# A change to a kernel

A Trainium2 kernel in Tile. Each change is traced through the code before it is run; then its result is given, and at the end why.

## The reference

~~~python
import numpy as np
import jax
import jax.numpy as jnp
def _softmax(x, axis=-1):
    return jax.nn.softmax(x, axis=axis)
def _gelu(x):
    return jax.nn.gelu(x, approximate=True)
def _silu(x):
    return jax.nn.silu(x)
def _sigmoid(x):
    return jax.nn.sigmoid(x)
def _layernorm(x, axis=-1, eps=1e-5):
    m = jnp.mean(x, axis=axis, keepdims=True)
    v = jnp.var(x, axis=axis, keepdims=True)
    return (x - m) / jnp.sqrt(v + eps)
def _scatter_add(tgt, idx, src, axis=0):
    return tgt.at[idx].add(src)
def _segment_sum(src, seg, n):
    return jax.ops.segment_sum(src, seg, n)
kernel_name = 'mk_adj_seq_d1_adj_256_870abe'
def setup_inputs(seed: int = 0):
    np.random.seed(seed)
    _w = jnp.asarray
    def _rec_inputs():
        import jax
        import jax.numpy as jnp
        _gk = jax.random.key(seed)
        x = -9.806e-05 + 1 * jax.random.normal(jax.random.fold_in(_gk, 1), (16, 1024, 256), jnp.float32)
        _a = jax.random.bernoulli(jax.random.fold_in(_gk, 2), 0.00390625, (1024, 1024))
        _a = jnp.logical_or(_a, jnp.swapaxes(_a, -1, -2))
        _a = jnp.logical_or(_a, jnp.eye(1024, dtype=bool))
        _af = _a.astype(jnp.float32)
        _af = _af * jax.random.uniform(jax.random.fold_in(_gk, 3), (1024, 1024), jnp.float32, 0.05, 0.189921)
        adj = _af
        return x, adj
    x, adj = _rec_inputs()
    def _L0_gnn_setup():
        import jax, jax.numpy as jnp
        import numpy as np
        B, C, D = (16, 128, 256)
        key = jax.random.key(seed)
        ks = jax.random.split(key, 12)
        s = 0.05
        return {'h_t': jax.random.normal(ks[0], (B, C, D), jnp.float32), 'A_a': jax.random.normal(ks[1], (C, C), jnp.float32) * s, 'A_m': jax.random.normal(ks[2], (C, C), jnp.float32) * s, 'W1': jax.random.normal(ks[3], (2 * D, D), jnp.float32) * s, 'b1': jax.random.normal(ks[4], (D,), jnp.float32) * s, 'W2': jax.random.normal(ks[5], (D, 1), jnp.float32) * s, 'b2': jax.random.normal(ks[6], (1,), jnp.float32) * s, 'Wa': jax.random.normal(ks[7], (D, D), jnp.float32) * s, 'ba': jax.random.normal(ks[8], (D,), jnp.float32) * s, 'Wm': jax.random.normal(ks[9], (D, D), jnp.float32) * s, 'bm': jax.random.normal(ks[10], (D,), jnp.float32) * s, 'beta1': jnp.float32(1.0), 'beta2': jnp.float32(1.0), 'beta3': jnp.float32(1.0)}
    _L0_gnn_all = _L0_gnn_setup()
    _L0_gnn_in = {k: v for k, v in _L0_gnn_all.items() if k in ('W1', 'b1', 'W2', 'b2', 'Wa', 'ba', 'Wm', 'bm', 'beta1', 'beta2', 'beta3', )}
    del _L0_gnn_all
    return {
        "x": x,
        "adj": adj,
        "L0_gnn_W1": _L0_gnn_in["W1"],
        "L0_gnn_b1": _L0_gnn_in["b1"],
        "L0_gnn_W2": _L0_gnn_in["W2"],
        "L0_gnn_b2": _L0_gnn_in["b2"],
        "L0_gnn_Wa": _L0_gnn_in["Wa"],
        "L0_gnn_ba": _L0_gnn_in["ba"],
        "L0_gnn_Wm": _L0_gnn_in["Wm"],
        "L0_gnn_bm": _L0_gnn_in["bm"],
        "L0_gnn_beta1": _L0_gnn_in["beta1"],
        "L0_gnn_beta2": _L0_gnn_in["beta2"],
        "L0_gnn_beta3": _L0_gnn_in["beta3"],
    }
def reference(x, adj, L0_gnn_W1, L0_gnn_b1, L0_gnn_W2, L0_gnn_b2, L0_gnn_Wa, L0_gnn_ba, L0_gnn_Wm, L0_gnn_bm, L0_gnn_beta1, L0_gnn_beta2, L0_gnn_beta3):
    import jax
    import jax.numpy as jnp
    def _L0_gnn_ref(h_t, A_a, A_m, W1, b1, W2, b2, Wa, ba, Wm, bm, beta1, beta2, beta3):
        import jax, jax.numpy as jnp
        import numpy as np
        B, C, D = (16, 128, 256)
        d = h_t.shape[-1]
        pre_u = jnp.einsum('bud,dk->buk', h_t, W1[:d])
        pre_v = jnp.einsum('bvd,dk->bvk', h_t, W1[d:])
        hidden = jax.nn.relu(pre_u[:, :, None, :] + pre_v[:, None, :, :] + b1)
        S = jax.nn.sigmoid(jnp.einsum('buvk,ko->buvo', hidden, W2)[..., 0] + b2[0])
        a_t = jnp.einsum('buv,bud->bvd', S * A_a, h_t)
        m_t = jnp.einsum('uv,bud->bvd', A_m, h_t) * h_t
        z_t = beta1 * h_t + beta2 * (jnp.einsum('bvd,de->bve', a_t, Wa) + ba) + beta3 * (jnp.einsum('bvd,de->bve', m_t, Wm) + bm)
        return z_t
    x = _L0_gnn_ref(x, adj, adj, L0_gnn_W1, L0_gnn_b1, L0_gnn_W2, L0_gnn_b2, L0_gnn_Wa, L0_gnn_ba, L0_gnn_Wm, L0_gnn_bm, L0_gnn_beta1, L0_gnn_beta2, L0_gnn_beta3)
    return x
~~~

## The kernel

This version passes the check below. Parts that the changes do not touch are left out, as marked.

~~~python
from contextlib import ExitStack
import concourse.bass as bass
import concourse.tile as tile
from concourse import bass_isa, mybir
from concourse._compat import with_exitstack
FP = mybir.dt.float32
FR = mybir.dt.float32r
I32 = mybir.dt.int32
AF = mybir.ActivationFunctionType
ALU = mybir.AluOpType
AX = mybir.AxisListType
P = 128
@with_exitstack
def kernel_body(
    ctx: ExitStack,
    tc: tile.TileContext,
    x: bass.AP,
    xT: bass.AP,
    adj: bass.AP,
    adjT: bass.AP,
    W1: bass.AP,
    b1: bass.AP,
# ... lines 23 to 32 left out
):
    nc = tc.nc
    B, N, D = x.shape
    NT = N // P
    DC = D // P
    GB = 4
    NG = B // GB
    GD = GB * D
    W = 64
    NW = P // W
    TW = 5
    E = TW * P
    S = 24
    U = W // 2
    Q = 4
    V = W // Q
    QUARTERS = [[0], [0, 1], [1, 2], [2, 3], [3]]
    RC = 5 + S
    BIG = float(N * N)
    assert D == 256 and DC == 2 and NW == 2 and S % 8 == 0 and TW == Q + 1
    const = ctx.enter_context(tc.tile_pool(name="const", bufs=1))
    dram = ctx.enter_context(tc.tile_pool(name="dram", bufs=1, space=bass.MemoryType.DRAM))
    table = [dram.tile([N, 2 * GD], FP, name=f"table{g}") for g in range(NG)]
    adj_flat = adjT.rearrange("v (u one) -> (v u) one", one=1)
    x_rows = x.rearrange("b n d -> n b d")
    xT_rows = xT.rearrange("b (c p) n -> p (b c) n", p=P)
    def load_rows(src, n, name, engine=nc.scalar):
        t = const.tile([P, n], FP, name=name)
        engine.dma_start(t, bass.AP(tensor=src.tensor, offset=src.offset, ap=[[0, P], [1, n]]))
        return t
    def load_weights(src, name, engine=nc.scalar):
        t = const.tile([P, DC, D], FP, name=name)
        engine.dma_start(t, src.rearrange("(c p) k -> p c k", p=P))
        return t
# ... lines 67 to 70 left out
    b2_b = load_rows(b2, 1, "b2_b")
    def fixed(shape, name, dt=FP):
        return const.tile(shape, dt, name=name)
# ... lines 74 to 91 left out
    MID = TW // 2
# ... lines 93 to 117 left out
    ahead = sums[:, 0].rearrange("p w q v -> p (w q) v")
# ... lines 119 to 122 left out
    def of(q, n=1):
        return hv[:, :, q:q + n, :].to_broadcast([P, NW, n, V])
# ... lines 125 to 139 left out
    nc.vector.tensor_scalar(edge, inw, 0.0, None, ALU.is_equal)
    def spread(parts, v):
        nc.vector.tensor_copy(parts, v)
        nc.vector.tensor_tensor(parts[W:], v[W:], parts[W:].bitcast(FP), ALU.subtract)
        nc.vector.tensor_scalar(parts, parts.bitcast(FP), edge, None, ALU.mult)
    b1_p = fixed([P, D], "b1_p", FR)
    bias_p = fixed([P, D], "bias_p", FR)
    uidx = const.tile([P, NT * NW, TW], I32, name="uidx")
    vidx = const.tile([P, NT * NW, TW], I32, name="vidx")
    val = const.tile([P, NT * NW, TW], FP, name="val")
    onehot = const.tile([P, NT * NW, 2 * Q, V], mybir.dt.bfloat16, name="onehot")
    whose = const.tile([P, NT * NW, E], mybir.dt.uint8, name="whose")
    thr = const.tile([P, NT], FP, name="thr")
    rest = const.tile([P, NT], FP, name="rest")
    nc.gpsimd.memset(val, 0.0)
    turns = const.tile([P, NT + 1], I32, name="turns")
    main = ctx.enter_context(ExitStack())
    gat = main.enter_context(tc.tile_pool(name="gat", bufs=1))
    one = main.enter_context(tc.tile_pool(name="one", bufs=1))
    big = main.enter_context(tc.tile_pool(name="big", bufs=2))
    hts = main.enter_context(tc.tile_pool(name="hts", bufs=NT + 2))
    hta = main.enter_context(tc.tile_pool(name="hta", bufs=2))
    wk = main.enter_context(tc.tile_pool(name="wk", bufs=3))
    psc = main.enter_context(tc.tile_pool(name="psc", bufs=2, space=bass.MemoryType.PSUM))
    psa = main.enter_context(tc.tile_pool(name="psa", bufs=1, space=bass.MemoryType.PSUM))
    psm = main.enter_context(tc.tile_pool(name="psm", bufs=2, space=bass.MemoryType.PSUM))
    def small(name):
        return psm.tile([P, 512], FP, name="misc")
    def aside(vt):
        return psc.tile([P, GD], FP, name="pc") if vt < EARLY - 1 else small("pl")
    NF = 7
    EARLY = 4
    fetched = []
    for i in range(NF):
        fetched.append(gat.tile([P, 2 * GD], FP, name=f"fetched{i}"))
    def lists(vt):
        key = fetched[vt + 1][:, :N] if vt < EARLY else big.tile([P, N], FP, name="key", bufs=1)
        (nc.sync if 2 <= vt < EARLY else nc.gpsimd).dma_start(key, adjT[vt * P:(vt + 1) * P, :])
        yield "load"
        R = wk.tile([P, RC], FP, name="R", bufs=4)
        top = R[:, 5:5 + S]
        count = wk.tile([P, 1], FP, name="count", bufs=4)
        unread = one.tile([P, N], mybir.dt.uint8, name="unread")
        for c in range(0, N, N if vt < EARLY else N // 2):
            c = slice(c, c + (N if vt < EARLY else N // 2))
            nc.vector.scalar_tensor_tensor(key[:, c], key[:, c], 0.0, ukey[:, c], ALU.not_equal, ALU.mult)
            yield "op"
        yield "slot"
        nc.scalar.activation(unread, key, AF.Sign, accum_out=count)
        yield "cut"
        cand = wk.tile([P, N // P, 8], FP, name="cand", bufs=2)
        for c in range(N // P):
            nc.vector.max(cand[:, c, :], key[:, c * P:(c + 1) * P])
            if c < N // P - 1:
                yield "op"
        yield "cut"
        cut = wk.tile([P, 1], FP, name="cut", bufs=2)
        nc.vector.tensor_reduce(cut, cand[:, :, 7], AX.X, ALU.max)
        yield "op"
        keys = cand.rearrange("p c e -> p (c e)")
        nc.vector.scalar_tensor_tensor(keys, keys, cut, keys, ALU.is_ge, ALU.mult)
        yield "op"
        for s in range(0, S, 8):
            nc.vector.max(top[:, s:s + 8], keys)
            yield "op"
            if s + 8 < S:
                nc.vector.scalar_tensor_tensor(keys, keys, top[:, s + 7:s + 8], keys, ALU.is_lt, ALU.mult)
                yield "op"
        used = wk.tile([P, S], FP, name="used", bufs=4)
        nc.vector.tensor_scalar(used, top, 0.0, None, ALU.is_gt, ALU.add, accum_out=R[:, 0:1])
        yield "op"
        nc.vector.tensor_scalar(R[:, 2:3], row, float(N), float(vt * P * N), ALU.mult, ALU.add)
# ... lines 212 to 217 left out
        for i in range(4):
            nc.tensor.matmul(pw[:, i:i + 1], sums[:, i].rearrange("p w q v -> p (w q v)"), R[:, 0:1],
                             start=True, stop=True)
        yield "wait"
        first = R[:, 1:2]
        from_ = wk.tile([P, 1], FP, name="from", bufs=4)
        nc.vector.tensor_scalar(from_, pw[:, 1:2], base, low_, ALU.add, ALU.max)
        yield "op"
        nc.vector.scalar_tensor_tensor(first, from_, high_, pw[:, 0:1], ALU.min, ALU.add)
        yield "op"
        nc.vector.tensor_scalar(from_, pw[:, 2:3], second_, since, ALU.add, ALU.max)
        yield "op"
        nc.vector.tensor_tensor(from_, pw[:, 3:4], from_, ALU.max)
        yield "op"
        held = wk.tile([P, 1], FP, name="held", bufs=4)
        nc.vector.tensor_scalar(held, first, -1.0, until, ALU.mult, ALU.add)
        yield "op"
        nc.vector.tensor_scalar(held, held, 0.0, R[:, 0:1], ALU.max, ALU.min)
        yield "op"
        nc.vector.scalar_tensor_tensor(held, first, from_, held, ALU.is_ge, ALU.mult)
        yield "op"
        nc.vector.tensor_tensor(R[:, 0:1], held, first, ALU.add)
        yield "op"
        nc.vector.tensor_tensor(rest[:, vt:vt + 1], count, held, ALU.subtract)
        yield "cut"
        mark = big.tile([P, E], FP, name="made", bufs=1)
        nc.vector.tensor_scalar(mark, slot, R[:, 0:1], None, ALU.is_lt)
        yield "op"
        none = wk.tile([P, 1], FP, name="none", bufs=4)
        nc.vector.tensor_scalar(none, held, 0.0, float(N + 1), ALU.is_equal, ALU.mult)
        yield "op"
        nc.vector.tensor_scalar(held, held, -1.0, None, ALU.add)
        yield "op"
        nc.vector.scalar_tensor_tensor(mark, slot, first, mark, ALU.is_ge, ALU.mult)
        yield "op"
        last = wk.tile([P, 1], FP, name="last", bufs=4)
        nc.vector.scalar_tensor_tensor(used, nth, held, top, ALU.is_equal, ALU.mult, accum_out=last)
        yield "op"
        nc.vector.tensor_tensor(thr[:, vt:vt + 1], last, none, ALU.add)
        yield "op"
        RR = wk.tile([P, NW, RC], FP, name="RR", bufs=2)
        few = wk.tile([P, E], mybir.dt.uint8, name="few", bufs=2)
        yield "slot"
        nc.scalar.copy(few, mark)
        for w, mine in enumerate((soon, late)):
            nc.vector.tensor_scalar(RR[:, w, :], R, mine, None, ALU.mult)
        yield "step"
        for w in range(NW):
            for h in range(2):
                (nc.gpsimd if vt < EARLY else nc.scalar).dma_start(whose[h * W:(h + 1) * W, vt * NW + w, :], few[w * W:(w + 1) * W])
        pe = aside(vt)
        for j in range(TW):
            nc.tensor.matmul(pe[:, j * NW * RC:(j + 1) * NW * RC], mark[:, j * P:(j + 1) * P],
                             RR.rearrange("p w r -> p (w r)"), start=True, stop=True)
        M = NW * TW
        L = wk.tile([P, M, RC], FP, name="L", bufs=2)
        nc.scalar.copy(L.rearrange("p (w j) r -> p w j r", w=NW),
                       pe[:, :M * RC].rearrange("p (j w r) -> p w j r", w=NW, r=RC))
        yield "wait"
        s_of = wk.tile([P, M], FP, name="s_of", bufs=2)
        nc.vector.tensor_tensor(s_of, slot_of.rearrange("p w j -> p (w j)"), L[:, :, 1], ALU.subtract)
        yield "op"
        eq = wk.tile([P, M, S], FP, name="eq", bufs=1)
        nc.vector.tensor_tensor(eq, nth.unsqueeze(1).to_broadcast([P, M, S]),
                                s_of.unsqueeze(2).to_broadcast([P, M, S]), ALU.is_equal)
        yield "op"
        nc.vector.tensor_tensor(eq, eq, L[:, :, 5:], ALU.mult)
        yield "op"
        k_of = wk.tile([P, M], FP, name="k_of", bufs=2)
        nc.vector.tensor_reduce(k_of, eq, AX.X, ALU.add)
        yield "op"
        sl = slice(vt * NW, (vt + 1) * NW)
        nc.vector.tensor_scalar(uidx[:, sl].rearrange("p w j -> p (w j)"), k_of, -1.0, float(N), ALU.mult, ALU.add)
        yield "op"
        nc.vector.tensor_tensor(k_of, L[:, :, 2], k_of, ALU.subtract)
        yield "op"
        nc.vector.scalar_tensor_tensor(k_of, L[:, :, 3], -BIG, k_of, ALU.mult, ALU.add)
# ... lines 295 to 307 left out
    wanted = []
    def fetch_val(n):
        for i, j in wanted[:n]:
            nc.gpsimd.indirect_dma_start(
                out=val[:, i, j:j + 1], out_offset=None, in_=adj_flat,
                in_offset=bass.IndirectOffsetOnAxis(ap=vidx[:, i, j:j + 1], axis=0),
                bounds_check=N * N - 1, oob_is_err=False)
        del wanted[:n]
    longest = const.tile([P, NT], FP, name="longest")
    def count_rest():
        most = const.tile([P, 1], FP, name="most")
        nc.vector.tensor_reduce(most, longest, AX.X, ALU.max)
        nc.vector.tensor_copy(turns[:, :NT], longest)
        nc.vector.tensor_copy(turns[:, NT:], most)
    due = {}
    def after(step, f):
        due.setdefault(step, []).append(f)
    FIRST = 6
    order = [(g, vt) for some in (range(FIRST), range(FIRST, NT)) for g in range(2) for vt in some]
# ... lines 327 to 330 left out
    def load_hT(k):
        g, nt = k
        hTs[k] = hta.tile([P, GB, DC, P], FP, name="hT_") if k in aside_ else hts.tile([P, GB, DC, P], FP, name="hT")
        nc.sync.dma_start(hTs[k].rearrange("p b c n -> p (b c) n"),
                          xT_rows[:, g * GB * DC:(g + 1) * GB * DC, nt * P:(nt + 1) * P])
    def copy_h(k, engine=nc.scalar):
        g, nt = k
        engine.dma_start(table[g][nt * P:(nt + 1) * P, GD:].rearrange("n (b d) -> n b d", b=GB),
                            x_rows[nt * P:(nt + 1) * P, g * GB:(g + 1) * GB, :])
    def half_product(p, hT, wt, h, begun):
        for bb in range(2):
            for i in range(DC):
                nc.tensor.matmul(p[:, bb * D:(bb + 1) * D], hT[:, 2 * h + bb, i, :], wt[:, i, :],
                                 start=(i == 0 and not begun), stop=(i == DC - 1), skip_group_check=begun)
    def add_row(p, parts):
        nc.tensor.matmul(p, unit, parts.unsqueeze(1).to_broadcast([P, 2, D]),
                         start=True, stop=False, skip_group_check=True)
    def rows(k, tab=None):
        g, nt = k
        tab = big.tile([P, GD], FP, name="tab", bufs=1) if tab is None else tab
        for h in range(2):
            step = yield
            c = slice(2 * h * D, (2 * h + 2) * D)
            p = small("p")
            half_product(p, hTs[k], w_u, h, False)
            nc.scalar.copy(tab[:, c], p)
            if h == 1 and k in again:
                del hTs[k]
        after(step + 1, lambda: nc.sync.dma_start(table[g][nt * P:(nt + 1) * P, :GD], tab))
    cuts = {}
    def halves(k):
        X = cuts[k] = big.tile([P, NW, GD], FR, name="X")
        low = one.tile([P, GD], FP, name="low")
# ... lines 364 to 378 left out
    main.enter_context(tc.manual_schedule(
        engines={engines.PE, engines.DVE, engines.Activation, engines.Pool, engines.SP}))
    def do(step):
        for f in due.pop(step, ()):
            f()
    def go(gen, step):
        try:
            gen.send(step)
        except StopIteration:
            pass
    T = TW * NW
    BS = NG * NT
    def where(n):
        k, s = divmod(n, T)
        w, j = divmod(s, TW)
        return k, *order[k], w, j
    def fetch(n):
        k, g, vt, w, j = where(n)
        nc.gpsimd.indirect_dma_start(
            out=fetched[n % NF], out_offset=None, in_=table[g],
            in_offset=bass.IndirectOffsetOnAxis(ap=uidx[:, vt * NW + w, j:j + 1], axis=0),
            bounds_check=N - 1, oob_is_err=False)
    def whole(pieces):
        return (said for said in pieces if said not in ("op", "slot"))
    made = [whole(lists(vt)) if vt < EARLY else lists(vt) for vt in range(NT)]
    turn = [(g, vt) for g in range(2) for vt in (*range(FIRST, NT), *range(FIRST))]
    tabs = [fetched[0][:, :GD], fetched[NF - 1][:, :GD], *(f[:, GD:] for f in fetched)]
# ... lines 406 to 411 left out
    COPIES = 2
# ... lines 413 to 417 left out
    piece = None
    parts = halves(0)
    for t, turns_ in enumerate(script):
        step = t - 100
# ... lines 422 to 442 left out
    do(len(script) - 100)
    def scale_late():
        nc.vector.tensor_scalar(ba_b, ba_b, be2, None, ALU.mult)
        nc.vector.scalar_tensor_tensor(bias, bias, be3, ba_b, ALU.mult, ALU.add)
        spread(bias_p, bias)
        nc.vector.tensor_scalar(w_a, w_a, be2, None, ALU.mult)
        nc.vector.tensor_scalar(w_m, w_m, be3, None, ALU.mult)
    ts, gates = {}, {}
    marks, pcs, accs, evs, hbs, LTs, lefts = {}, {}, {}, {}, {}, {}, {}
    def load_mark(q):
        marks[q] = big.tile([P, E], FR, name="mark")
        nc.scalar.copy(marks[q], whose[:, order[q // NW][1] * NW + q % NW, :])
    def expand(n):
        k, g, vt, w, j = where(n)
        pcs[n] = psc.tile([P, GD], FP, name="pc")
        for h in range(2):
            c = slice(2 * h * D, (2 * h + 2) * D)
            nc.tensor.matmul(pcs[n][:, c], marks[n // TW][:, j * P:(j + 1) * P], cuts[k][:, w, c],
                             start=True, stop=True)
    def left_adj(n):
        k, g, vt, w, j = where(n)
        i = vt * NW + w
        m = len(QUARTERS[j])
        o = max(2 * j - 1, 0)
        lefts[n] = wk.tile([P, 2, 2 * GB, V], FP, name="left")
        nc.scalar.activation(lefts[n][:, :m, 1::GB, :],
                             onehot[:, i, o:o + m, :].unsqueeze(2).to_broadcast([P, m, GB // 2, V]),
                             AF.Copy, scale=val[:, i, j:j + 1])
    running = []
    def piece_of(r, n):
        said = next(r[0], None)
        if said is None:
            running.remove(r)
        else:
            r[1:] = said not in ("slot", "step"), n + {"load": 4, "wait": 2, "slot": 1, "step": 1}.get(said, 0)
    def fill(n, gap=True):
        for r in running:
            if r[1] == gap and r[2] <= n:
                piece_of(r, n)
                break
    def add(n):
        ts[n] = t = fetched[n % NF][:, :GD]
        nc.vector.tensor_tensor(t, t, pcs.pop(n), ALU.add)
    def gate(n):
        t = ts.pop(n).rearrange("p (b d) -> p b d", b=GB)
        sc = wk.tile([P, GB], FP, name="sc")
        for b in range(GB):
            fill(n)
            nc.vector.scalar_tensor_tensor(t[:, b, :], t[:, b, :], 0.0, w2_b,
                                           ALU.max, ALU.mult, accum_out=sc[:, b:b + 1])
        gates[n] = wk.tile([P, 1, GB, 1], FP, name="gt")
        nc.scalar.activation(gates[n].rearrange("p i b j -> p (i b j)"), sc, AF.Sigmoid, bias=b2_b)
    def weigh(n):
        m = len(QUARTERS[n % TW])
        left = lefts[n]
        nc.gpsimd.tensor_tensor(left[:, :m, ::2, :], left[:, :m, 1:2, :].to_broadcast([P, m, GB, V]),
                                gates.pop(n).to_broadcast([P, m, GB, V]), ALU.mult)
    def aggregate(n):
        k, g, vt, w, j = where(n)
        left, f = lefts.pop(n), fetched[n % NF]
        for i, q in enumerate(QUARTERS[j]):
            h, r = divmod(q, 2)
            first = j == h * MID and r == 0
            if first:
                accs[h] = psa.tile([P, 2, D], FP, name=f"acc{h}")
            for b in range(GB):
                nc.tensor.matmul(accs[h][b * 2 * V:(b + 1) * 2 * V, r, :],
                                 left[:, i, 2 * b - b % 2:2 * b - b % 2 + 2].rearrange("p k v -> p (k v)"), f[:, GD + b * D:GD + (b + 1) * D],
                                 start=first, stop=(j == q + 1), skip_group_check=True)
    def half_end(n, q):
        evs[q] = one.tile([P, 2, D], FP, name=f"ev{q}")
        nc.scalar.copy(evs[q], accs.pop(q))
    def turn_over(k, w, q, step):
        if w == 0 and q == 0:
            LTs[k] = one.tile([P, GB, 2, DC, P], FP, name="LT")
        LT = LTs[k]
        pt = small("pt").rearrange("p (r k c v) -> p r k c v", r=2, c=DC, v=V)
        ev = evs.pop(q)
        for i in range(4):
            r, c = divmod(i, DC)
            nc.tensor.transpose(pt[:, r, :, c, :], ev[:, r, c * P:(c + 1) * P], ident)
        v = slice(w * W + q * U, w * W + (q + 1) * U)
        r = (w * W + q * U) // V
        nc.scalar.copy(LT.rearrange("p b k c (r v) -> p r (b k c) v", v=V)[:, r:r + 2],
                       pt.rearrange("p r k c v -> p r (k c) v"))
        apart = k == BS - 1 and w == NW - 1
        if not apart:
            if not q:
                return
            v = slice(w * W, (w + 1) * W)
        def times_h():
            m = LT.rearrange("p (b two) k c n -> p b (two k c) n", two=2)[:, :, DC:3 * DC, v]
            h = hTs[order[k]].rearrange("p (b two) c n -> p b (two c) n", two=2)[:, :, :, v]
            nc.vector.tensor_tensor(m, m, h, ALU.mult)
            if w == NW - 1 and q == 1:
                del hTs[order[k]]
        after(step + (1 if k == BS - 1 else 2), times_h)
    def block_end(k):
        g, vt = order[k]
        hb = hbs[k]
        for h in range(2):
            for i, wt in ((1, w_a), (0, w_m)):
                step = yield
                if i:
                    pz = small("pz")
                    add_row(pz, bias_p)
                for bb in range(2):
                    for c in range(DC):
                        nc.tensor.matmul(pz[:, bb * D:(bb + 1) * D], LTs[k][:, 2 * h + bb, i if bb else 1 - i, c, :], wt[:, c, :],
                                         start=False, stop=(i == 0 and c == DC - 1), skip_group_check=True)
            sl = slice(2 * h, 2 * h + 2)
            after(step + 1, lambda sl=sl, pz=pz: nc.vector.scalar_tensor_tensor(
                hb[:, sl], hb[:, sl], be1, pz.rearrange("p (b d) -> p b d", b=2), ALU.mult, ALU.add))
        after(step + 3, lambda: nc.sync.dma_start(
            out[g * GB:(g + 1) * GB, vt * P:(vt + 1) * P, :].rearrange("b p d -> p b d"), hb))
        del hbs[k], LTs[k]
    tails = [(0, W, 0), (0, W, 1), (W, U, 2), (W + U, U, 3)]
    def tail_rows(t, v, m, f):
        g, vt = order[BS - 1]
        for i in range(P // m):
            b = g * GB + i + (f * P // m if m == W else 0)
            yield hbs[BS - 1][i * m:(i + 1) * m, f, :], t[b, vt * P + v:vt * P + v + m, :]
    def tail(parts, step):
        LT, hb = LTs[BS - 1], hbs[BS - 1]
        v, m, f = parts[0]
        c = P // m
        pz = small("pz")
        n = len(parts) * D
        nc.tensor.matmul(pz[:, :n], unit, bias_p.unsqueeze(1).to_broadcast([P, len(parts), D]),
                         start=True, stop=False, skip_group_check=True)
        for i, wt in enumerate((w_m, w_a)):
            for r in range(len(parts)):
                for d in range(DC):
                    for b in range(c):
                        bb = r * c + b
                        nc.tensor.matmul(pz[b * m:(b + 1) * m, r * D:(r + 1) * D], LT[:, bb, i if bb % 2 else 1 - i, d, v:v + m],
                                         wt[:, d, :], start=False, stop=(i == 1 and d == DC - 1), skip_group_check=True)
            if i == 0:
                step = yield
        def add():
            z = hb[:, f:f + len(parts), :]
            nc.vector.scalar_tensor_tensor(z, z, be1, pz[:, :n].rearrange("p (r d) -> p r d", d=D), ALU.mult, ALU.add)
            for part in parts:
                for i, (z, o) in enumerate(tail_rows(out, *part)):
                    (nc.scalar if i % 2 else nc.sync).dma_start(o, z)
        after(step + 1, add)
    advance = {0: (3,), 2: (3,), 4: (3,)}
    start_list = dict(zip((0, 16, 48, 88), range(EARLY, NT)))
    loads, at = {}, {}
    def plan(blocks, ns):
        for k, (load, *pieces) in zip(blocks, ns):
            loads[load] = k
            at.update((n, k) for n in pieces)
    plan(turn[NT:], ((0, 5, 8), (6, 12, 15), (12, 18, 22), (17, 25, 28), (24, 32, 35), (31, 38, 42), (38, 45, 48),
                     (43, 50, 52)))
    plan([(2, vt) for vt in range(NT)], ((60 + 10 * i, 68 + 10 * i, 71 + 10 * i) for i in range(NT)))
    plan([(3, vt) for vt in range(NT)], ((141, 149, 151), (149, 158, 161), *((153 + 10 * i, 161 + 10 * i, 168 + 10 * i)
                                                                             for i in range(2, NT - 1)), (222, 230, 232)))
    plan(again, ((103,), (113,), (125,), (133,)))
    begun = set(turn[:NT])
    end = parts = piece = last = None
    load_mark(0)
    for n in range(2):
        expand(n)
    left_adj(0)
    total = BS * T
    add(0)
    for n in range(total + 2):
        k, s = divmod(n, T)
        if n + 2 < total:
            expand(n + 2)
        if 1 <= n <= total:
            weigh(n - 1)
        if n + 1 < total:
            add(n + 1)
        if 1 <= n <= total:
            aggregate(n - 1)
            fetch_val(2)
            if n - 1 + NF < total:
                fetch(n - 1 + NF)
            if n % TW in (0, MID + 1):
                half_end(n - 1, 0 if n % TW else 1)
        if n < total:
            gate(n)
            if n + 1 < total:
                left_adj(n + 1)
        if n % TW == 1 and n // TW + 1 < total // TW:
            load_mark(n // TW + 1)
        do(n)
        if n == 1:
            w_a = load_weights(Wa, "w_a", nc.sync)
            w_m = load_weights(Wm, "w_m", nc.sync)
            bias = load_rows(bm, D, "bias", nc.sync)
            ba_b = load_rows(ba, D, "ba_b", nc.sync)
            be1 = load_rows(beta1, 1, "be1", nc.sync)
            be2 = load_rows(beta2, 1, "be2", nc.sync)
            be3 = load_rows(beta3, 1, "be3", nc.sync)
            after(10, scale_late)
        if s == 0 and 0 < k < BS:
            hbs[k - 1] = big.tile([P, GB, D], FP, name="h_blk", bufs=1)
            g, vt = order[k - 1]
            nc.sync.dma_start(hbs[k - 1], x_rows[vt * P:(vt + 1) * P, g * GB:(g + 1) * GB, :])
        if n == total - 6:
            hbs[BS - 1] = hts.tile([P, GB, DC, P], FP, name="hT").rearrange("p b c n -> p b (c n)")
            for v, m, f in tails:
                for h, o in tail_rows(x, v, m, f):
                    nc.sync.dma_start(h, o)
        for i in advance.get(n, ()):
            next(made[i], None)
        if n in start_list:
            running.append([made[start_list[n]], True, n])
            piece_of(running[-1], n)
        fill(n, False)
        if (s == 1 and 0 < k < BS) or n == total:
            turn_over(k - 1, 1, 1, n)
        if s in (3, 4, 5, 6) and 0 < k < BS:
            if s == 3:
                end = block_end(k - 1)
                next(end)
            go(end, n)
        if s == 7 and k < BS:
            turn_over(k, 0, 0, n)
            turn_over(k, 0, 1, n)
        if s == 9 and k < BS:
            turn_over(k, 1, 0, n)
        if n == total - 2:
            end = tail(tails[:2], n)
            next(end)
        elif n == total - 1:
            go(end, n)
        elif n >= total:
            end = tail([tails[2 + n - total]], n)
# ... lines 675 to 689 left out
        if n in at:
            if at[n] != last:
                last = at[n]
                piece = rows(last)
                next(piece)
            go(piece, n)
        if n == 120:
            nc.gpsimd.partition_all_reduce(longest, rest, P, bass_isa.ReduceOp.max)
            after(n + 12, count_rest)
    do(total + 2)
    assert not due and not hTs and all(next(x, None) is None for x in made)
    main.close()
    any_left = nc.values_load(turns[0:1, NT:NT + 1], min_val=0, max_val=N,
                              skip_runtime_bounds_check_because="a count of at most N")
    with tc.If(any_left > 0):
        with ExitStack() as s2:
            fb = s2.enter_context(tc.tile_pool(name="fb", bufs=1))
            fw = s2.enter_context(tc.tile_pool(name="fw", bufs=2))
            fps = s2.enter_context(tc.tile_pool(name="fps", bufs=1, space=bass.MemoryType.PSUM))
            for vt in range(NT):
                hb = fb.tile([P, B, D], FP, name="fb_h")
                nc.sync.dma_start(hb, x_rows[vt * P:(vt + 1) * P, :, :])
                pvb = fb.tile([P, B, D], FP, name="fb_pv")
                for b in range(B):
                    hT = fw.tile([P, DC, P], FP, name="fb_hT")
                    nc.sync.dma_start(hT, xT_rows[:, b * DC:(b + 1) * DC, vt * P:(vt + 1) * P])
                    pp = fps.tile([P, D], FP, name="fb_pp")
# ... lines 717 to 719 left out
                adj_b = fb.tile([P, N], FP, name="fb_adj")
                nc.sync.dma_start(adj_b, adjT[vt * P:(vt + 1) * P, :])
                key = fb.tile([P, N], FP, name="fb_key")
                nc.vector.scalar_tensor_tensor(key, adj_b, 0.0, ukey, ALU.not_equal, ALU.mult)
                nc.vector.scalar_tensor_tensor(key, key, thr[:, vt:vt + 1], key, ALU.is_lt, ALU.mult)
                am = fb.tile([P, 2, B, D], FP, name="fb_am")
                nc.vector.memset(am, 0.0)
                f = fb.tile([P, 2 * GD], FP, name="fb_f")
# ... lines 728 to 730 left out
                with tc.For_i(0, n_turns, 1):
                    top = fw.tile([P, 8], FP, name="fb_top")
                    nc.vector.max(top, key)
                    idx = fw.tile([P, 1], I32, name="fb_idx")
                    nc.vector.tensor_scalar(idx, top[:, 0:1], -1.0, float(N), ALU.mult, ALU.add)
                    v1 = fw.tile([P, 1], FP, name="fb_val")
                    pick = fw.tile([P, N], FP, name="fb_pick", bufs=1)
# ... lines 738 to 740 left out
                    for g in range(NG):
# ... lines 742 to 745 left out
                        sc = fw.tile([P, GB], FP, name="fb_sc")
                        for b in range(GB):
                            hid = fw.tile([P, D], FP, name="fb_hid")
# ... lines 749 to 751 left out
                        wt = fw.tile([P, GB], FP, name="fb_wt")
# ... lines 753 to 764 left out
                for b in range(B):
                    pt = fps.tile([P, 2, DC, P], FP, name="fb_pt")
                    lt = fw.tile([P, 2, DC, P], FP, name="fb_lt")
# ... lines 768 to 771 left out
                    pz = fps.tile([P, D], FP, name="fb_pz")
# ... lines 773 to 778 left out
_W = ["W1", "b1", "W2", "b2", "Wa", "ba", "Wm", "bm", "beta1", "beta2", "beta3"]
_OUTS = [((16, 1024, 256), "float32")]
def kernel(**inputs):
# ... lines 782 to 793 left out
    for name, a in laid.items():
        a = _np.ascontiguousarray(a)
        arrays[f"in_{name}_dram"] = a
        args.append(nc.dram_tensor(f"in_{name}_dram", a.shape, _mybir.dt.from_np(a.dtype), kind="ExternalInput").ap())
    for i, (shape, dtype) in enumerate(_OUTS):
        dt = _mybir.dt.from_np(_np.dtype(dtype))
        args.append(nc.dram_tensor(f"out_{i}_dram", shape, dt, kind="ExternalOutput").ap())
# ... lines 801 to 805 left out
~~~

## The check

Each version is built for the chip and then run in the instruction-level simulator with its race detector on. The run must end, and the outputs must be finite and agree with the reference within bounds. A version can fail by a data race, a semaphore race, a deadlock, NaN or inf, wrong values, a read of memory that it has not written, or a refusal by the build. The simulator fills memory that was never written with NaN and refuses most reads of bytes that still belong to an earlier tile. Tile gives a tile its slot at its first write; tiles of one tag take their slots in the order in which the code first writes them, while other ready work may be reordered; a deadlock over slots is found when the kernel is built.

## Change 1, to the kernel above

~~~diff
--- before.py
+++ after.py
@@ -160,6 +160,9 @@
     hts = main.enter_context(tc.tile_pool(name="hts", bufs=NT + 2))
     hta = main.enter_context(tc.tile_pool(name="hta", bufs=2))
     wk = main.enter_context(tc.tile_pool(name="wk", bufs=3))
+    lst = ExitStack()
+    lists_done = lst.close
+    lst = lst.enter_context(tc.tile_pool(name="lst", bufs=1))
     psc = main.enter_context(tc.tile_pool(name="psc", bufs=2, space=bass.MemoryType.PSUM))
     psa = main.enter_context(tc.tile_pool(name="psa", bufs=1, space=bass.MemoryType.PSUM))
     psm = main.enter_context(tc.tile_pool(name="psm", bufs=2, space=bass.MemoryType.PSUM))
@@ -168,18 +171,19 @@
     def aside(vt):
         return psc.tile([P, GD], FP, name="pc") if vt < EARLY - 1 else small("pl")
     NF = 7
+    at_slot, free = {}, list(range(NF))
     EARLY = 4
     fetched = []
     for i in range(NF):
         fetched.append(gat.tile([P, 2 * GD], FP, name=f"fetched{i}"))
     def lists(vt):
-        key = fetched[vt + 1][:, :N] if vt < EARLY else big.tile([P, N], FP, name="key", bufs=1)
+        key = fetched[vt + 1][:, :N] if vt < EARLY else lst.tile([P, N], FP, name="key", bufs=1)
         (nc.sync if 2 <= vt < EARLY else nc.gpsimd).dma_start(key, adjT[vt * P:(vt + 1) * P, :])
         yield "load"
-        R = wk.tile([P, RC], FP, name="R", bufs=4)
+        R = lst.tile([P, RC], FP, name="R", bufs=4)
         top = R[:, 5:5 + S]
-        count = wk.tile([P, 1], FP, name="count", bufs=4)
-        unread = one.tile([P, N], mybir.dt.uint8, name="unread")
+        count = lst.tile([P, 1], FP, name="count", bufs=4)
+        unread = lst.tile([P, N], mybir.dt.uint8, name="unread")
         for c in range(0, N, N if vt < EARLY else N // 2):
             c = slice(c, c + (N if vt < EARLY else N // 2))
             nc.vector.scalar_tensor_tensor(key[:, c], key[:, c], 0.0, ukey[:, c], ALU.not_equal, ALU.mult)
@@ -187,13 +191,13 @@
         yield "slot"
         nc.scalar.activation(unread, key, AF.Sign, accum_out=count)
         yield "cut"
-        cand = wk.tile([P, N // P, 8], FP, name="cand", bufs=2)
+        cand = lst.tile([P, N // P, 8], FP, name="cand", bufs=2)
         for c in range(N // P):
             nc.vector.max(cand[:, c, :], key[:, c * P:(c + 1) * P])
             if c < N // P - 1:
                 yield "op"
         yield "cut"
-        cut = wk.tile([P, 1], FP, name="cut", bufs=2)
+        cut = lst.tile([P, 1], FP, name="cut", bufs=2)
         nc.vector.tensor_reduce(cut, cand[:, :, 7], AX.X, ALU.max)
         yield "op"
         keys = cand.rearrange("p c e -> p (c e)")
@@ -205,7 +209,7 @@
             if s + 8 < S:
                 nc.vector.scalar_tensor_tensor(keys, keys, top[:, s + 7:s + 8], keys, ALU.is_lt, ALU.mult)
                 yield "op"
-        used = wk.tile([P, S], FP, name="used", bufs=4)
+        used = lst.tile([P, S], FP, name="used", bufs=4)
         nc.vector.tensor_scalar(used, top, 0.0, None, ALU.is_gt, ALU.add, accum_out=R[:, 0:1])
         yield "op"
         nc.vector.tensor_scalar(R[:, 2:3], row, float(N), float(vt * P * N), ALU.mult, ALU.add)
@@ -220,7 +224,7 @@
                              start=True, stop=True)
         yield "wait"
         first = R[:, 1:2]
-        from_ = wk.tile([P, 1], FP, name="from", bufs=4)
+        from_ = lst.tile([P, 1], FP, name="from", bufs=4)
         nc.vector.tensor_scalar(from_, pw[:, 1:2], base, low_, ALU.add, ALU.max)
         yield "op"
         nc.vector.scalar_tensor_tensor(first, from_, high_, pw[:, 0:1], ALU.min, ALU.add)
@@ -229,7 +233,7 @@
         yield "op"
         nc.vector.tensor_tensor(from_, pw[:, 3:4], from_, ALU.max)
         yield "op"
-        held = wk.tile([P, 1], FP, name="held", bufs=4)
+        held = lst.tile([P, 1], FP, name="held", bufs=4)
         nc.vector.tensor_scalar(held, first, -1.0, until, ALU.mult, ALU.add)
         yield "op"
         nc.vector.tensor_scalar(held, held, 0.0, R[:, 0:1], ALU.max, ALU.min)
@@ -240,23 +244,23 @@
         yield "op"
         nc.vector.tensor_tensor(rest[:, vt:vt + 1], count, held, ALU.subtract)
         yield "cut"
-        mark = big.tile([P, E], FP, name="made", bufs=1)
+        mark = lst.tile([P, E], FP, name="made", bufs=1)
         nc.vector.tensor_scalar(mark, slot, R[:, 0:1], None, ALU.is_lt)
         yield "op"
-        none = wk.tile([P, 1], FP, name="none", bufs=4)
+        none = lst.tile([P, 1], FP, name="none", bufs=4)
         nc.vector.tensor_scalar(none, held, 0.0, float(N + 1), ALU.is_equal, ALU.mult)
         yield "op"
         nc.vector.tensor_scalar(held, held, -1.0, None, ALU.add)
         yield "op"
         nc.vector.scalar_tensor_tensor(mark, slot, first, mark, ALU.is_ge, ALU.mult)
         yield "op"
-        last = wk.tile([P, 1], FP, name="last", bufs=4)
+        last = lst.tile([P, 1], FP, name="last", bufs=4)
         nc.vector.scalar_tensor_tensor(used, nth, held, top, ALU.is_equal, ALU.mult, accum_out=last)
         yield "op"
         nc.vector.tensor_tensor(thr[:, vt:vt + 1], last, none, ALU.add)
         yield "op"
-        RR = wk.tile([P, NW, RC], FP, name="RR", bufs=2)
-        few = wk.tile([P, E], mybir.dt.uint8, name="few", bufs=2)
+        RR = lst.tile([P, NW, RC], FP, name="RR", bufs=2)
+        few = lst.tile([P, E], mybir.dt.uint8, name="few", bufs=2)
         yield "slot"
         nc.scalar.copy(few, mark)
         for w, mine in enumerate((soon, late)):
@@ -270,20 +274,20 @@
             nc.tensor.matmul(pe[:, j * NW * RC:(j + 1) * NW * RC], mark[:, j * P:(j + 1) * P],
                              RR.rearrange("p w r -> p (w r)"), start=True, stop=True)
         M = NW * TW
-        L = wk.tile([P, M, RC], FP, name="L", bufs=2)
+        L = lst.tile([P, M, RC], FP, name="L", bufs=2)
         nc.scalar.copy(L.rearrange("p (w j) r -> p w j r", w=NW),
                        pe[:, :M * RC].rearrange("p (j w r) -> p w j r", w=NW, r=RC))
         yield "wait"
-        s_of = wk.tile([P, M], FP, name="s_of", bufs=2)
+        s_of = lst.tile([P, M], FP, name="s_of", bufs=2)
         nc.vector.tensor_tensor(s_of, slot_of.rearrange("p w j -> p (w j)"), L[:, :, 1], ALU.subtract)
         yield "op"
-        eq = wk.tile([P, M, S], FP, name="eq", bufs=1)
+        eq = lst.tile([P, M, S], FP, name="eq", bufs=1)
         nc.vector.tensor_tensor(eq, nth.unsqueeze(1).to_broadcast([P, M, S]),
                                 s_of.unsqueeze(2).to_broadcast([P, M, S]), ALU.is_equal)
         yield "op"
         nc.vector.tensor_tensor(eq, eq, L[:, :, 5:], ALU.mult)
         yield "op"
-        k_of = wk.tile([P, M], FP, name="k_of", bufs=2)
+        k_of = lst.tile([P, M], FP, name="k_of", bufs=2)
         nc.vector.tensor_reduce(k_of, eq, AX.X, ALU.add)
         yield "op"
         sl = slice(vt * NW, (vt + 1) * NW)
@@ -394,8 +398,9 @@
         return k, *order[k], w, j
     def fetch(n):
         k, g, vt, w, j = where(n)
+        at_slot[n] = free.pop(0)
         nc.gpsimd.indirect_dma_start(
-            out=fetched[n % NF], out_offset=None, in_=table[g],
+            out=fetched[at_slot[n]], out_offset=None, in_=table[g],
             in_offset=bass.IndirectOffsetOnAxis(ap=uidx[:, vt * NW + w, j:j + 1], axis=0),
             bounds_check=N - 1, oob_is_err=False)
     def whole(pieces):
@@ -447,7 +452,6 @@
         spread(bias_p, bias)
         nc.vector.tensor_scalar(w_a, w_a, be2, None, ALU.mult)
         nc.vector.tensor_scalar(w_m, w_m, be3, None, ALU.mult)
-    ts, gates = {}, {}
     marks, pcs, accs, evs, hbs, LTs, lefts = {}, {}, {}, {}, {}, {}, {}
     def load_mark(q):
         marks[q] = big.tile([P, E], FR, name="mark")
@@ -464,7 +468,7 @@
         i = vt * NW + w
         m = len(QUARTERS[j])
         o = max(2 * j - 1, 0)
-        lefts[n] = wk.tile([P, 2, 2 * GB, V], FP, name="left")
+        lefts[n] = wk.tile([P, 2, 2 * GB - 1, V], FP, name="left", bufs=5)
         nc.scalar.activation(lefts[n][:, :m, 1::GB, :],
                              onehot[:, i, o:o + m, :].unsqueeze(2).to_broadcast([P, m, GB // 2, V]),
                              AF.Copy, scale=val[:, i, j:j + 1])
@@ -481,25 +485,24 @@
                 piece_of(r, n)
                 break
     def add(n):
-        ts[n] = t = fetched[n % NF][:, :GD]
+        t = fetched[at_slot[n]][:, :GD]
         nc.vector.tensor_tensor(t, t, pcs.pop(n), ALU.add)
     def gate(n):
-        t = ts.pop(n).rearrange("p (b d) -> p b d", b=GB)
+        m = len(QUARTERS[n % TW])
+        t = fetched[at_slot[n]][:, :GD].rearrange("p (b d) -> p b d", b=GB)
         sc = wk.tile([P, GB], FP, name="sc")
         for b in range(GB):
             fill(n)
             nc.vector.scalar_tensor_tensor(t[:, b, :], t[:, b, :], 0.0, w2_b,
                                            ALU.max, ALU.mult, accum_out=sc[:, b:b + 1])
-        gates[n] = wk.tile([P, 1, GB, 1], FP, name="gt")
-        nc.scalar.activation(gates[n].rearrange("p i b j -> p (i b j)"), sc, AF.Sigmoid, bias=b2_b)
-    def weigh(n):
-        m = len(QUARTERS[n % TW])
-        left = lefts[n]
-        nc.gpsimd.tensor_tensor(left[:, :m, ::2, :], left[:, :m, 1:2, :].to_broadcast([P, m, GB, V]),
-                                gates.pop(n).to_broadcast([P, m, GB, V]), ALU.mult)
+        gt = wk.tile([P, GB], FP, name="gt")
+        nc.scalar.activation(gt, sc, AF.Sigmoid, bias=b2_b)
+        for b in range(GB):
+            nc.scalar.activation(lefts[n][:, :m, 2 * b, :], lefts[n][:, :m, 1 + b // 2 * GB, :],
+                                 AF.Copy, scale=gt[:, b:b + 1])
     def aggregate(n):
         k, g, vt, w, j = where(n)
-        left, f = lefts.pop(n), fetched[n % NF]
+        left, f = lefts.pop(n), fetched[at_slot[n]]
         for i, q in enumerate(QUARTERS[j]):
             h, r = divmod(q, 2)
             first = j == h * MID and r == 0
@@ -536,7 +539,7 @@
             nc.vector.tensor_tensor(m, m, h, ALU.mult)
             if w == NW - 1 and q == 1:
                 del hTs[order[k]]
-        after(step + (1 if k == BS - 1 else 2), times_h)
+        after(step + (1 if k == BS - 1 or w else 2), times_h)
     def block_end(k):
         g, vt = order[k]
         hb = hbs[k]
@@ -553,7 +556,7 @@
             sl = slice(2 * h, 2 * h + 2)
             after(step + 1, lambda sl=sl, pz=pz: nc.vector.scalar_tensor_tensor(
                 hb[:, sl], hb[:, sl], be1, pz.rearrange("p (b d) -> p b d", b=2), ALU.mult, ALU.add))
-        after(step + 3, lambda: nc.sync.dma_start(
+        after(step + 2, lambda: nc.sync.dma_start(
             out[g * GB:(g + 1) * GB, vt * P:(vt + 1) * P, :].rearrange("b p d -> p b d"), hb))
         del hbs[k], LTs[k]
     tails = [(0, W, 0), (0, W, 1), (W, U, 2), (W + U, U, 3)]
@@ -597,74 +600,24 @@
                      (43, 50, 52)))
     plan([(2, vt) for vt in range(NT)], ((60 + 10 * i, 68 + 10 * i, 71 + 10 * i) for i in range(NT)))
     plan([(3, vt) for vt in range(NT)], ((141, 149, 151), (149, 158, 161), *((153 + 10 * i, 161 + 10 * i, 168 + 10 * i)
-                                                                             for i in range(2, NT - 1)), (222, 230, 232)))
+                                                                             for i in range(2, NT - 1)), (220, 228, 230)))
     plan(again, ((103,), (113,), (125,), (133,)))
     begun = set(turn[:NT])
     end = parts = piece = last = None
-    load_mark(0)
-    for n in range(2):
-        expand(n)
-    left_adj(0)
-    total = BS * T
-    add(0)
-    for n in range(total + 2):
-        k, s = divmod(n, T)
-        if n + 2 < total:
-            expand(n + 2)
-        if 1 <= n <= total:
-            weigh(n - 1)
-        if n + 1 < total:
-            add(n + 1)
-        if 1 <= n <= total:
-            aggregate(n - 1)
-            fetch_val(2)
-            if n - 1 + NF < total:
-                fetch(n - 1 + NF)
-            if n % TW in (0, MID + 1):
-                half_end(n - 1, 0 if n % TW else 1)
-        if n < total:
-            gate(n)
-            if n + 1 < total:
-                left_adj(n + 1)
-        if n % TW == 1 and n // TW + 1 < total // TW:
-            load_mark(n // TW + 1)
-        do(n)
-        if n == 1:
-            w_a = load_weights(Wa, "w_a", nc.sync)
-            w_m = load_weights(Wm, "w_m", nc.sync)
-            bias = load_rows(bm, D, "bias", nc.sync)
-            ba_b = load_rows(ba, D, "ba_b", nc.sync)
-            be1 = load_rows(beta1, 1, "be1", nc.sync)
-            be2 = load_rows(beta2, 1, "be2", nc.sync)
-            be3 = load_rows(beta3, 1, "be3", nc.sync)
-            after(10, scale_late)
-        if s == 0 and 0 < k < BS:
-            hbs[k - 1] = big.tile([P, GB, D], FP, name="h_blk", bufs=1)
-            g, vt = order[k - 1]
-            nc.sync.dma_start(hbs[k - 1], x_rows[vt * P:(vt + 1) * P, g * GB:(g + 1) * GB, :])
-        if n == total - 6:
-            hbs[BS - 1] = hts.tile([P, GB, DC, P], FP, name="hT").rearrange("p b c n -> p b (c n)")
-            for v, m, f in tails:
-                for h, o in tail_rows(x, v, m, f):
-                    nc.sync.dma_start(h, o)
-        for i in advance.get(n, ()):
-            next(made[i], None)
-        if n in start_list:
-            running.append([made[start_list[n]], True, n])
-            piece_of(running[-1], n)
-        fill(n, False)
-        if (s == 1 and 0 < k < BS) or n == total:
+    def products(n, k, s):
+        nonlocal end, parts, piece, last
+        if (s == 2 and 0 < k < BS) or n == total:
             turn_over(k - 1, 1, 1, n)
-        if s in (3, 4, 5, 6) and 0 < k < BS:
-            if s == 3:
+        if s in (4, 5, 6, 7) and 0 < k < BS:
+            if s == 4:
                 end = block_end(k - 1)
                 next(end)
             go(end, n)
-        if s == 7 and k < BS:
+        if s == (8 if n < total - T else 7) and k < BS:
             turn_over(k, 0, 0, n)
             turn_over(k, 0, 1, n)
-        if s == 9 and k < BS:
-            turn_over(k, 1, 0, n)
+        if (s == 0 and 0 < k < BS) or n == total - 1:
+            turn_over(k - (s == 0), 1, 0, n)
         if n == total - 2:
             end = tail(tails[:2], n)
             next(end)
@@ -693,6 +646,85 @@
                 piece = rows(last)
                 next(piece)
             go(piece, n)
+    load_mark(0)
+    for n in range(2):
+        expand(n)
+    left_adj(0)
+    total = BS * T
+    ROOM, MORE = 140, 1
+    ahead = NF
+    add(0)
+    def refill():
+        nonlocal ahead
+        while free and ahead < total:
+            fetch(ahead)
+            ahead += 1
+    def gather_in(n):
+        aggregate(n)
+        free.append(at_slot.pop(n))
+        fetch_val(2)
+        refill()
+        if (n + 1) % TW in (0, MID + 1):
+            half_end(n, 0 if (n + 1) % TW else 1)
+    done = 0
+    for n in range(total + 2):
+        k, s = divmod(n, T)
+        if n < total - 3:
+            last_in = n - 1 if n % 2 else done
+        else:
+            last_in = n
+        while done < min(last_in, total):
+            gather_in(done)
+            done += 1
+        if n % TW == 1 and n // TW + 1 < total // TW:
+            load_mark(n // TW + 1)
+        if n < 120:
+            if n + 2 < total:
+                expand(n + 2)
+            products(n, k, s)
+        if n + 1 < total:
+            add(n + 1)
+        if n < total:
+            gate(n)
+            if n + 1 < total:
+                left_adj(n + 1)
+        do(n)
+        if n >= 120 and n + 2 < total:
+            expand(n + 2)
+        if n == 1:
+            w_a = load_weights(Wa, "w_a", nc.sync)
+            w_m = load_weights(Wm, "w_m", nc.sync)
+            bias = load_rows(bm, D, "bias", nc.sync)
+            ba_b = load_rows(ba, D, "ba_b", nc.sync)
+            be1 = load_rows(beta1, 1, "be1", nc.sync)
+            be2 = load_rows(beta2, 1, "be2", nc.sync)
+            be3 = load_rows(beta3, 1, "be3", nc.sync)
+            after(10, scale_late)
+        if s == 0 and 0 < k < BS:
+            hbs[k - 1] = big.tile([P, GB, D], FP, name="h_blk", bufs=1)
+            g, vt = order[k - 1]
+            nc.sync.dma_start(hbs[k - 1], x_rows[vt * P:(vt + 1) * P, g * GB:(g + 1) * GB, :])
+        if n == total - 6:
+            hbs[BS - 1] = hts.tile([P, GB, DC, P], FP, name="hT").rearrange("p b c n -> p b (c n)")
+            for v, m, f in tails:
+                for h, o in tail_rows(x, v, m, f):
+                    nc.sync.dma_start(h, o)
+        for i in advance.get(n, ()):
+            next(made[i], None)
+        if n in start_list:
+            running.append([made[start_list[n]], True, n])
+            piece_of(running[-1], n)
+        fill(n, False)
+        if n >= 120:
+            products(n, k, s)
+        if n == ROOM:
+            assert not running and all(next(x, None) is None for x in made)
+            lists_done()
+            more = main.enter_context(tc.tile_pool(name="more", bufs=1))
+            for i in range(MORE):
+                free.append(len(fetched))
+                fetched.append(more.tile([P, 2 * GD], FP, name=f"fetched{len(fetched)}"))
+            refill()
         if n == 120:
             nc.gpsimd.partition_all_reduce(longest, rest, P, bass_isa.ReduceOp.max)
             after(n + 12, count_rest)
~~~

### Trace

1. The diff in order:
- New SBUF pool `lst` after `wk`; `lists_done` closes it.
- `at_slot`, `free` are added; `fetch`, `add`, `gate` and `aggregate` index `fetched` by `at_slot[n]`.
- `lists` takes its tiles from `lst`.
- `left` goes from `[P, 2, 8, V]` with 3 buffers to `[P, 2, 7, V]` with 5.
- `weigh` goes; `gate` now does four `nc.scalar.activation` multiplies into `lefts[n]`.
- `times_h` and the output DMA run one step earlier.
- The last row plan goes from `(222, 230, 232)` to `(220, 228, 230)`.
- The loop is reordered: `products`, `gather_in` in pairs, `refill`, and at `ROOM` = 140 `lst` closes and one `fetched` tile opens.

2. Seven columns in `left`: does any index reach column 7? `1::GB` gives columns 1 and 5. The gate writes 2*b = 0, 2, 4, 6, reading `1 + b // 2 * GB` = 1, 1, 5, 5. `aggregate` reads `2 * b - b % 2` plus two: 0:2, 1:3, 4:6, 5:7. Column 3 is neither written nor read. Every column that is read has a writer under the same `n`, since `left_adj(n)` is issued before `gate(n)`.

3. New ScalarE instructions: SBUF in and out, and `scale` is a `[P, 1]` slice of `gt`. The Trainium skill says an ACTIVATE may take scale as a per-partition pointer. It also warns that a same-engine read-after-write through such an operand is stale without a semaphore; all of these are ordinary tiles, so Tile draws the dependency from sigmoid to scale and emits the wait.

4. Slots of `left`: does the delayed aggregation use up five buffers? At odd n, `last_in = n - 1`: n=3 gathers 0 and 1, n=5 gathers 2 and 3. At n=4 `left_adj(5)` makes 2, 3, 4, 5 live; at n=6 it is 4 to 7. The slot of n+1 was held by n-4, which was aggregated in an earlier or the same iteration. Four live against five buffers, so no cycle here.

5. `fetched` slots: the first seven `fetch` calls are in left-out lines, and the old loop began at 7, so 0 to 6 were issued there. Each takes `free.pop(0)`. `gather_in(n)` returns the slot before `refill`, so `ahead` = done + 7. At n=4, done=2 and ahead=9; `add(5)` has its key. Tile's tracking of the tile orders the new gather after the matmuls that read it. Fetches come no earlier than before: at n=3, fetches 7 and 8 replace those of n=1 and 2. After 140 the extra tile gives done + 8: at n=155, fetches 160 and 161, where the old code fetched 160 at n=154.

6. Ends of halves: m=2 yields `ev0`, m=4 yields `ev1`; at s=7 done is past 6, so `turn_over(k, 0, 0)` and `(k, 0, 1)` find them. m=7 is gathered at s=9, used at the next s=0; m=9 is gathered at s=1, used at s=2. `times_h` falls at s=3 and `block_end` starts at s=4. The final block: n=319 has 317 and 318 gathered, n=320 gathers 319. These line up. The output DMA at s=9 follows the add at s=8, and the next `h_blk` opens at s=0.

7. PSUM `pc`, two buffers: `expand(n + 2)` follows `add(n)`, issued one iteration before. The slot is released in time on both sides of n=120.

8. Pool swap at n=140: `lst` is the last printed SBUF pool; its own tiles sum to more than 8 KiB (`key` 4096, `made` 2560, `few` 1280, `L` 2320 and others), so one 8192-byte tile fits. Are the lists finished? Block (0, 7) is position 13, n=130, and its gathers are issued by about 125, so the lists should be done before 140; the lines that drive this are partly left out (lists, kernel).

9. Row plan of group 3: do the new numbers stay distinct? The generator `(153 + 10 * i, 161 + 10 * i, 168 + 10 * i)` for i in 2 to 6 gives, for i=6, (213, 221, 228), which belongs to (3, 6). The last tuple, for (3, 7), is now (220, 228, 230). Both hold 228. `at.update((n, k) for n in pieces)` is a dictionary write, so at[228] = (3, 7) replaces (3, 6). With the old (222, 230, 232) there was no shared key.

10. Followed to the code: at n=221 `at[n] != last`, so `piece = rows((3, 6))`, `next(piece)`, `go(piece, 221)` runs h=0 and stops at the second `step = yield`. At n=228 at[228] is (3, 7), so `piece` is replaced by a new generator; h=0 runs at 228, h=1 at 230. The generator of (3, 6) never gets its second send. Its h=1 half is not computed, and the line behind the loop, `after(step + 1, lambda: nc.sync.dma_start(table[g][nt * P:(nt + 1) * P, :GD], tab))`, is never reached. No assert sees it: `due` has no entry left, and `hTs[(3, 6)]` is deleted by `times_h`.

11. Consequence: `table[3][768:896, :GD]` has no other writer in the printed lines; `copy_h` fills only `GD:`. The gathers of group 3 start at n=235 with item 240, indexed by `uidx`, which names neighbours u over all 1024 rows. Every vertex keeps its self loop, so vertices 768 to 895 at least name those rows. The DRAM rows were never written and hold the simulator's NaN. `add` reads it in `t`, and `sc`, the gate, the scaled `left`, `accs` and the output of group 3 are computed from `t`.

12. Weighing: the slot bookkeeping, `left` and the schedule shifts close. The collision at 228 is certain on every schedule. It shows as NaN coming from never-written DRAM rows; a report as a read of unwritten memory is the second possibility, since the fill is what marks it. The version is forecast to fail with NaN.

Verdict before the run: it produces NaN or inf (chance of passing: 6 in 100).

### Result

The version produced NaN or inf.

~~~text
NonfiniteError: table3_63 has 11264 nan elements, 4.296875% of the runs that the gather moves
~~~

## Trying a fix

Steps 9 to 11 found it. "table3_63" is group 3's table; 11264 NaN elements are 11 unwritten rows of GD = 1024, and 4.296875% is 11264 of the gather's 128 * 2048. The last tuple needs first and second pieces that no other entry of `at` uses; the other printed plans share none.

~~~diff
--- before.py
+++ after.py
@@ -601,5 +601,5 @@
     plan([(2, vt) for vt in range(NT)], ((60 + 10 * i, 68 + 10 * i, 71 + 10 * i) for i in range(NT)))
     plan([(3, vt) for vt in range(NT)], ((141, 149, 151), (149, 158, 161), *((153 + 10 * i, 161 + 10 * i, 168 + 10 * i)
-                                                                             for i in range(2, NT - 1)), (220, 228, 230)))
+                                                                             for i in range(2, NT - 1)), (220, 229, 230)))
     plan(again, ((103,), (113,), (125,), (133,)))
     begun = set(turn[:NT])
~~~

At 228 the rows of (3, 6) finish, and `do(229)` issues their store before (3, 7) first writes the single `tab` buffer. (3, 7) finishes at 230 and is stored at 231, ahead of fetch 240 at 235. The load stays at 220, which already ran. ACT must wait at 229 for the store, but that store needs nothing later. The reordered last blocks, not yet checked for values, are the remaining risk. Chance of passing: 88 in 100.

The patched version passed the check.

The patch cures the fault: pieces 228, 229 and 230 are distinct, and the whole program passed, though the patched version was not run on a chip. It gives up only the free step between the two pieces of (3, 7). That the load at 220 "already ran" is likely: left-out lines drive it. "11 unwritten rows" overstates: they are 11 of the gather's 128 rows, among which one table row may recur, and `copy_h` fills their `GD:` half. A check for repeated keys in `plan` could also be added at `at.update`.

## Why change 1 failed

The rule is from the code: one key of `at` holds one block, and a block's `rows` generator needs both its pieces before the store of its table rows is issued. Before the change, the last tuple `(222, 230, 232)` shared no piece with another. A chip is harmed too: no instruction writes the `:GD` half of those rows, so whatever DRAM held enters `add`.

The trace in hindsight. Step 9 decided it, and steps 10 and 11 carried it to the unwritten half of table 3. The message names the gather from that table, so the later path to the output that step 11 draws was not what the run reported.

Step 1 is wrong that `times_h` and the output DMA run one step earlier. Only the delays of the DMA and of `times_h` for w=1 are shorter: `turn_over(k - 1, 1, 1, n)` and `block_end` start one step later, so `times_h` for w=1 still falls at s=3 and the DMA at s=9, as step 6 has it. For w=0 the delay is unchanged and `turn_over` comes at s=8, so `times_h` falls one step later, except in the last block.

Step 6 has false words: "at s=7 done is past 6". The code says `s == (8 if n < total - T else 7)`, so s is 8 for all blocks but the last, and at n=7 `done` is 6 (items 4 and 5 are gathered there). Its finding stands, since m=2 and m=4 are gathered by then.

Step 8 says that the gathers of block (0, 7) are issued by about 125, but only the first is: items 130 to 139 are fetched from n=125 to n=135, still before 140. Step 8 rested partly on left-out lines; the patched version passed with `ROOM` at 140, so the assert there held. The message reports NaN rather than a read of unwritten memory, which settles the doubt in step 12.

To carry over. When a schedule tuple that feeds a step-to-block dictionary is moved, expand all the tuples that feed it and check that no piece step appears twice and that no block's piece falls between the two pieces of another, since `piece` holds one generator at a time; a lost step can drop the write at the end of a generator without any assert noticing.
